# A change to a kernel

A Trainium2 kernel in raw Bass. Each change is traced through the code before it is run; then its result is given, and at the end why.

## The inputs

From the reference program:

~~~python
kernel_name = 'mk_macaron_d2_jaxref_r8_693ff9'
~~~

The reference program's inputs, by name, type and shape:

~~~text
L0_attn_hidden_states: float32 [4, 1024, 128]
L0_attn_in_proj_w: float32 [512, 128]
L0_attn_out_proj_w: float32 [128, 256]
L0_attn_conv_w_f: float32 [256, 4]
L0_attn_conv_b_f: float32 [256]
L0_attn_x_proj_w_f: float32 [40, 256]
L0_attn_dt_proj_w_f: float32 [256, 8]
L0_attn_dt_proj_b_f: float32 [256]
L0_attn_A_log_f: float32 [256, 16]
L0_attn_D_f: float32 [256]
L0_attn_conv_w_r: float32 [256, 4]
L0_attn_conv_b_r: float32 [256]
L0_attn_x_proj_w_r: float32 [40, 256]
L0_attn_dt_proj_w_r: float32 [256, 8]
L0_attn_dt_proj_b_r: float32 [256]
L0_attn_A_log_r: float32 [256, 16]
L0_attn_D_r: float32 [256]
L0_ffn_Wr1: float32 [128, 32]
L0_ffn_br1: float32 [32]
L0_ffn_Wr2: float32 [32, 8]
L0_ffn_br2: float32 [8]
L0_ffn_Ws1: float32 [128, 512]
L0_ffn_bs1: float32 [512]
L0_ffn_Ws2: float32 [512, 128]
L0_ffn_bs2: float32 [128]
L0_ffn_We1: float32 [8, 128, 512]
L0_ffn_be1: float32 [8, 512]
L0_ffn_We2: float32 [8, 512, 128]
L0_ffn_be2: float32 [8, 128]
L1_attn_w_in: float32 [384, 128]
L1_attn_b_in: float32 [384]
L1_attn_w_out: float32 [128, 128]
L1_attn_b_out: float32 [128]
L1_ffn_w1_w: float32 [512, 128]
L1_ffn_w1_s: float32 [512]
L1_ffn_w2_w: float32 [512, 128]
L1_ffn_w2_s: float32 [512]
L1_ffn_h1_w: float32 [512, 512]
L1_ffn_h1_s: float32 [512]
L1_ffn_h2_w: float32 [512, 512]
L1_ffn_h2_s: float32 [512]
L1_ffn_w3_w: float32 [128, 512]
L1_ffn_w3_s: float32 [128]
~~~

## The kernel

This version passes the check below. Parts that the changes do not touch are left out, as marked.

~~~python
from contextlib import ExitStack
import numpy as np
import concourse.bass as bass
from concourse import mybir
F32 = mybir.dt.float32
F32R = mybir.dt.float32r
ACT = mybir.ActivationFunctionType
ALU = mybir.AluOpType
AX = mybir.AxisListType.X
P = 128
NBATCH, SEQ = 4, 1024
TOKENS = NBATCH * SEQ
TILES = TOKENS // P
BLK = 512
NBLK = TOKENS // BLK
TPB = BLK // P
EPS = 1e-5
def wait(eng, sem, value):
    if not isinstance(value, int) or value > 0:
        eng.wait_ge(sem, value)
class Chain:
    def __init__(self, eng, sem, base=0):
        self.eng, self.sem, self.base, self.n = eng, sem, base, 0
# ... lines 24 to 29 left out
class Phase:
    def __init__(self, nc, ctx, tag):
        self.nc, self.ctx, self.tag, self.sems = nc, ctx, tag, []
    def sb(self, name, shape, dt=F32):
        return self.ctx.enter_context(self.nc.sbuf_tensor(f"{self.tag}_{name}", shape, dt))
    def ps(self, name, shape, dt=F32):
        return self.ctx.enter_context(self.nc.psum_tensor(f"{self.tag}_{name}", shape, dt))
    def sem(self, name):
        s = self.ctx.enter_context(self.nc.semaphore(f"{self.tag}_{name}"))
        self.sems.append(s)
        return s
# ... lines 41 to 43 left out
        last = [n for n in nums if n + 1 not in nums]
# ... lines 45 to 52 left out
        last = dve.bn_stats(stats[:, t, :], x_tile(t))
# ... lines 54 to 57 left out
        last = dve.bn_aggr(mv[:, t, :], stats[:, t, :])
    return last
class Returned:
    def __init__(self, nc, ctx, tag, run, landed):
# ... lines 62 to 65 left out
        self.wab = ctx.enter_context(nc.sbuf_tensor(f"{tag}_wab", [P, 2, TILES], F32))
# ... lines 67 to 74 left out
    def weigh(self, act, ring, b, c, s_weighed):
        if c == 0:
            act.wait_ge(self.landed[b % 4], 32 * TPB * (self.run * NBLK // 4 + b // 4 + 1))
        for t in range(TPB):
            n = b * TPB + t
            at = (c * TPB + t) * P
            last = act.activation(ring[:, b % 4, at:at + P], ring[:, b % 4, at:at + P], ACT.Copy,
                                  scale=self.wab[:, c, n:n + 1])
# ... lines 83 to 93 left out
    def combine(self, dve, ring, s_read, x, b, ch):
        dve.wait_ge(self.landed[b % 4], 32 * TPB * (self.run * NBLK // 4 + b // 4 + 1))
        for c in range(2):
            for t in range(TPB):
                n = b * TPB + t
                xt = x[:, n * P:(n + 1) * P]
                at = (c * TPB + t) * P
# ... lines 101 to 107 left out
def moe_ffn(nc, tag, x, ident, w, rows, tail, loads=None):
    E = 8
    KC = 4
# ... lines 111 to 122 left out
    with ExitStack() as ctx:
        ph = Phase(nc, ctx, tag)
        sb, sem = ph.sb, ph.sem
# ... lines 126 to 130 left out
        C, at = {}, 0
# ... lines 132 to 134 left out
        NWG, NXG, NYT, NXN, NOB, NOA = 4, 3, 3, 4, 5, 5
# ... lines 136 to 170 left out
        U = ph.ps("U", [P, 4, BLK])
        Y = ph.ps("Y", [P, 2, BLK])
        R = ph.ps("R", [P, BLK])
        T = ph.ps("T", [P, BLK])
# ... lines 175 to 206 left out
        GROUPS = {(1, 2): (0, 1), (1, 3): (1, 3), (2, 0): (3, 4), (2, 1): (4, 5), (2, 2): (5, 6), (2, 3): (6, 8),
# ... lines 208 to 212 left out
        with nc.Block() as block:
# ... lines 214 to 231 left out
            def _(pe):
                def norm_T(b):
# ... lines 234 to 236 left out
                    for t in range(TPB):
                        c = slice(t * P, (t + 1) * P)
                        mm = pe.transpose(U[:, b % 2, c], xn[:, b % NXN, c], ident[:])
# ... lines 240 to 248 left out
                def logits(b):
                    pe.wait_ge(s_r1, b + 1)
                    for t in range(TPB):
                        at = (b * TPB + t) * E
                        mm = pe.matmul(T[:, at:at + P], r1[:, b % 2, t * P:(t + 1) * P], wr[:, 0:P],
# ... lines 254 to 280 left out
                def down(u):
# ... lines 282 to 288 left out
                    for k in range(KC):
# ... lines 290 to 293 left out
                        mm = pe.matmul(Y[:, q, :], w2h[:, v, c], hl[:, q, k, :], start=False, stop=(k == KC - 1))
                    mm.then_inc(s_dn, 1)
                def out_T(u):
                    pe.wait_ge(s_ye, u + 1)
                    wait(pe, s_yo, u)
                    for t in range(TPB):
                        c = slice(t * P, (t + 1) * P)
                        mm = pe.transpose(R[:, c], ysb[:, u % 2, c], ident[:])
                    mm.then_inc(s_yT, 1)
                def rows_T(j):
# ... lines 304 to 309 left out
                    for t in range(TPB):
                        c = slice(t * P, (t + 1) * P)
                        mm = pe.transpose(T[:, c], xg[:, j % NXG, c], ident[:])
# ... lines 313 to 402 left out
            def _(dve):
# ... lines 404 to 494 left out
                    dve.tensor_scalar(widx[:], ejc[:], C["part"], None, ALU.add).then_inc(s_ej, 1)
                def hot(q):
                    at = slice(q * TPB, (q + 1) * TPB)
# ... lines 498 to 597 left out
            def _(pool):
                def rstd_of(b):
                    at = slice(b * TPB, (b + 1) * TPB)
# ... lines 601 to 643 left out
def ternary_ffn(nc, tag, x, ident, w, stores=None, back=None):
    KC = 4
# ... lines 646 to 648 left out
    with ExitStack() as ctx:
        ph = Phase(nc, ctx, tag)
        sb, sem = ph.sb, ph.sem
        NW = 2 + KC + KC + 1
# ... lines 653 to 665 left out
        U = ph.ps("U", [P, 4, BLK])
        Y = ph.ps("Y", [P, 2, BLK])
        T = ph.ps("T", [P, 2, BLK])
# ... lines 669 to 708 left out
        with nc.Block() as block:
# ... lines 710 to 720 left out
            def _(pe):
# ... lines 722 to 726 left out
                def stage(i, s, a, first=False, after=None):
# ... lines 728 to 730 left out
                    for k in range(KC):
# ... lines 732 to 739 left out
                        else:
# ... lines 741 to 743 left out
                            for c in range(KC):
# ... lines 745 to 747 left out
                                mm = passes(U[:, n % 4, :], 2 + KC * (s - 1) + c, k, a, hh[:, a, src, c, :],
                                            hl[:, a, src, c, :], c == 0, c == KC - 1)
                            mm.then_inc(s_up, 1)
                def output(i, a):
                    wait(pe, s_yc, 2 * (i - 1) + a + 1)
                    for c in range(KC):
                        pe.wait_ge(s_hl, i * NHID + hid(2, a, c) + 1)
                        mm = passes(Y[:, a, :], NW - 1, c, a, hh[:, a, 0, c, :], hl[:, a, 0, c, :],
                                    c == 0, c == KC - 1)
                    mm.then_inc(s_y, 1)
                def norm_T(i, a):
                    pe.wait_ge(s_xn, 2 * i + a + 1)
                    wait(pe, s_x, 2 * (i - 1))
                    for t in range(TPB):
                        mm = pe.transpose(T[:, a, t * P:(t + 1) * P], xn[:, a, t, :], ident[:])
                    mm.then_inc(s_xT, 1)
                def sum_T(i, a):
                    pe.wait_ge(s_yc, 2 * i + a + 1)
                    pe.wait_ge(s_xl, 2 * (i + 1) + a + 1)
                    for t in range(TPB):
                        mm = pe.transpose(T[:, a, t * P:(t + 1) * P], outT[:, a, t * P:(t + 1) * P], ident[:])
                    mm.then_inc(s_aT, 1)
# ... lines 770 to 793 left out
            def _(act):
                def split_x(i, a):
                    act.wait_ge(s_xT, 2 * i + a + 1)
                    wait(act, s_up, (i - 1) * NPROD + first_prod[0, a] + 2 * KC)
                    act.activation(xh[:, a, :], T[:, a, :], ACT.Copy).then_inc(s_xh, 1)
                def high(i, a, k):
                    act.wait_ge(s_ud, i * DVE_READS + KC * a + k + 1)
                    act.activation(hh[:, a, 0, k, :], hf[:, k, :], ACT.Copy).then_inc(s_hh, 1)
                def split(n):
                    act.wait_ge(s_wst[n % 4], 16 * (n // 4 + 1))
                    act.activation(wh[:, n, :], wst[:, n % 4, :], ACT.Copy).then_inc(s_wsc, 1)
                def stage(i, s, a, first=False):
                    for k in range(KC):
# ... lines 807 to 816 left out
                        else:
                            act.activation(raw[:, k, :], U[:, n % 4, :], ACT.Gelu, scale=sc).then_inc(s_raw, 1)
# ... lines 819 to 851 left out
            def _(dve):
# ... lines 853 to 872 left out
                def stage(i, s, a, first=False, ch=None):
                    for k in range(KC):
                        h = hid(s, a, k)
                        if s == 0:
# ... lines 877 to 880 left out
                            dve.scalar_tensor_tensor(hf[:, k, :], U[:, (n + 1) % 4, :],
                                                     scal[:, KC + k:KC + k + 1], raw[:, k, :],
                                                     ALU.mult, ALU.mult).then_inc(s_ud, 1)
# ... lines 884 to 909 left out
                def update(i, a):
                    dve.wait_ge(s_aT, 2 * i + a + 1)
                    xb = x[:, bass.ds((2 * i + a) * BLK, BLK)]
                    dve.scalar_tensor_tensor(xb, T[:, a, :], 0.5, xb, ALU.mult, ALU.add).then_inc(s_x, 1)
# ... lines 914 to 916 left out
                def pair(i, first=False, ch=None):
                    if ch is None:
                        ch = Chain(dve, s_gch, 2 + 2 * i + (NBLK if back else 0))
                    for a in range(2):
                        stage(i, 0, a, first, ch)
                        if not first:
                            update(i - 1, a)
# ... lines 924 to 954 left out
                update(NPAIR - 1, 0)
                update(NPAIR - 1, 1)
# ... lines 957 to 989 left out
def mamba(nc, tag, x, ident, w, back):
    NS = 16
    DBC = 2 * 2 * NS
    DBL = DBC + 8
    HALF = 2
    NCH = SEQ // BLK
    TPS = SEQ // P
    PADW = 3
    TAPS = 4
    UB = NS * HALF
# ... lines 1000 to 1012 stand in the diff
                    7: ("dt", 0, 0), 9: ("dt", 1, 0), 10: ("T", 0, 1), 12: ("x", 0, 1), 14: ("x", 1, 1)}
# ... lines 1014 to 1020 stand in the diff
            uses.update({0: ("dt", 0, b + 1), (8 if t == 3 else 7): ("dt", 1, b + 1)})
        if b + 2 < NB and t < 2:
            uses.update({1: ("x", 0, b + 2), 3: ("x", 1, b + 2), 10: ("xp", 0, b + 2)})
        if b + 2 < NB and t >= 2:
# ... lines 1025 to 1030 stand in the diff
    def silus_of(b):
        if b == -1:
            return {}
        if b == 0:
            return {2: (1, None), 12: (2, 0)}
        t = b % 4
        if not has_scan(b):
            return {}
# ... lines 1039 to 1045 stand in the diff
    def slot_of(b, lag, kind):
        use = lambda v: uses_of(b).get(v - lag)
        return lambda v: use(v) if use(v) and use(v)[0] == kind else None
    with ExitStack() as ctx:
        ph = Phase(nc, ctx, tag)
        sb, sem = ph.sb, ph.sem
        wi = sb("wi", [P, 512])
        wzh, wzl = sb("wzh", [P, 256], F32R), sb("wzl", [P, 256], F32R)
        wch, wcl = sb("wch", [P, 2, TAPS, 256], F32R), sb("wcl", [P, 2, TAPS, 256], F32R)
        vecs = sb("vecs", [P, 3, 2, HALF])
        xpw = sb("xpw", [P, 2, HALF, DBL])
        dtw = sb("dtw", [DBL, 2, HALF, P])
        alog, aneg = sb("alog", [P, 2, HALF, NS]), sb("aneg", [P, 2, HALF, NS])
        wo = sb("wo", [P, HALF, P])
        sel = sb("sel", [P, NS, P], F32R)
# ... lines 1061 to 1066 left out
        zs = sb("zs", [P, HALF, NCH, BLK])
        xs = sb("xs", [P, 4, HALF, BLK])
        dbl = sb("dbl", [DBL, 2, BLK])
        bcs = sb("bcs", [P, 4, BLK], F32R)
        dt, u = sb("dt", [P, 2, HALF, BLK]), sb("u", [P, 2, HALF, BLK])
        ROUNDS = UB // RING
        HW = BLK + ROUNDS
# ... lines 1074 to 1079 stand in the diff
        diag = sb("diag", [P, 2, HALF, P])
        ring = sb("ring", [P, 4, 2 * BLK])
        Y = ph.ps("Y", [P, HALF, BLK])
        BX = ph.ps("BX", [P, 2 + BRING, BLK])
        O = ph.ps("O", [P, BLK])
        crow = nc.dram_tensor(f"{tag}_crow", (4, NS, BLK), F32, kind="Internal").ap()
# ... lines 1086 to 1091 left out
        s_O, s_Od, s_Oa = sem("O"), sem("Od"), sem("Oa")
        s_xs, s_zs = sem("xs"), sem("zs")
        s_dbl, s_bcs, s_crow = sem("dbl"), sem("bcs"), sem("crow")
        s_ab, s_ee, s_uu, s_ln, s_um = sem("ab"), sem("ee"), sem("uu"), sem("ln"), sem("um")
        s_sr, s_co = sem("sr"), sem("co")
# ... lines 1097 to 1102 stand in the diff
        s_ye, s_g = sem("ye"), sem("g")
        GROUPS = (slice(0, TPB), slice(TPB, TPS)) + tuple(slice(i * TPS, (i + 1) * TPS) for i in range(1, NBATCH))
        RETURNS = {(0, 4): (2, None), (1, 6): (3, 2), (2, 6): (4, None), (3, 10): (5, 3),
                   (4, 10): (6, None), (5, 10): (7, 4)}
# ... lines 1107 to 1112 stand in the diff
        def window(b, g):
            _, d, _ = place(b)
            r = g // RING
            first = b % 2 == 0
            start = (ROUNDS - r if first else 0) if d == 0 else (r if first else ROUNDS)
            carry = BLK - 1 + ROUNDS - r if d == 0 else r
            return g % RING, slice(start, start + BLK), slice(carry, carry + 1)
        def row_bank(Q):
            return (0, 4, 1)[Q % BRING]
        def half_bank(Q):
            return 2 + Q % 2
        def both_banks(Q):
            first, second = half_bank(Q), row_bank(Q)
            if second > first:
                return BX[:, first:second + 1:second - first, :]
            return BX[:, first:(second - 1 if second else None):second - first, :]
        def chunk(c):
            return slice(c * BLK, (c + 1) * BLK)
        def padded(c, shift=0):
            return slice(PADW + c * BLK + shift, PADW + (c + 1) * BLK + shift)
        with nc.Block() as block:
            @block.sync
            def _(sp):
                sp.dma_start(wi[:], w["in_proj"]).then_inc(s_ldw, 16)
# ... lines 1137 to 1139 left out
                sp.dma_start(sels, w["bc_sel"][:, 0:NS, :]).then_inc(s_sel, 16)
                for b in range(NB):
                    sp.wait_ge(s_crow, 16 * (b + 1))
                    for v in range(NS):
                        wait(sp, s_hc, 2 * (b * NS + v - RING) + 2)
                        sp.dma_start(cb[:, v % RING, :], crow[b % 4, v:v + 1, :].partition_broadcast(P))\
                          .then_inc(s_cb[v % RING], 16)
            @block.tensor
# ... lines 1148 to 1154 stand in the diff
                    wait(pe, s_scan, 2 * (Q - BRING) + 2)
# ... lines 1156 to 1164 stand in the diff
                    wait(pe, s_Od, through("D", b, v - 1))
                    wait(pe, s_Oa, through("A", b, v - 1))
                    if kind == "T":
                        pe.wait_ge(s_xn, 2 * i + c + 1)
                        for t in range(TPB):
                            mm = pe.transpose(O[:, t * P:(t + 1) * P], xn[:, t, :], ident[:])
                    elif kind == "x":
                        f = slice(part * P, (part + 1) * P)
                        for s in range(TAPS):
                            k = TAPS - 1 - s
                            at = padded(c, s if e else -s)
                            pe.matmul(O[:], wch[:, e, k, f], xh[:, at], start=s == 0, stop=False)
                            pe.matmul(O[:], wcl[:, e, k, f], xh[:, at], start=False, stop=False)
                            mm = pe.matmul(O[:], wch[:, e, k, f], xl[:, at], start=False, stop=s == TAPS - 1)
                    elif kind == "z":
                        f = slice(part * P, (part + 1) * P)
                        pe.matmul(O[:], wzh[:, f], xh[:, padded(c)], start=True, stop=False)
                        pe.matmul(O[:], wzl[:, f], xh[:, padded(c)], start=False, stop=False)
                        mm = pe.matmul(O[:], wzh[:, f], xl[:, padded(c)], start=False, stop=True)
                    elif kind == "xp":
                        if tb == 0:
                            pe.wait_ge(s_Oa, through("A", b, v - 1))
                        else:
                            pe.wait_ge(s_xs, tb)
                        for h in range(HALF):
                            mm = pe.matmul(O[0:DBL, :], xpw[:, e, h, :], xs[:, tb % 4, h, :],
                                           start=h == 0, stop=h == 1)
# ... lines 1192 to 1197 stand in the diff
                            for h in range(HALF):
                                mm = pe.matmul(O[:, t * P:(t + 1) * P], ys[:, h, c, t * P:(t + 1) * P],
                                               wo[:, h, :], start=h == 0, stop=h == 1)
                    mm.then_inc(s_O, 1)
                def open_y(b):
# ... lines 1203 to 1205 left out
                    elif b % 4 == 1:
                        pe.wait_ge(s_ye, 4 * i + 2)
                    elif b % 4 == 2:
# ... lines 1209 to 1211 left out
                    for h in range(HALF):
                        pe.matmul(Y[:, h, :], diag[:, d, h, :], xs[:, b % 4, h, :], start=True, stop=False)
                        if d == 1:
                            pe.matmul(Y[:, h, :], ident[:], ys[:, h, c, :], start=False, stop=False)
                def add_y(b, v):
                    if v == 0:
                        open_y(b)
# ... lines 1219 to 1225 stand in the diff
                    if b == -1:
                        pe.wait_ge(s_pad, 4)
                    if b == 0:
                        pe.wait_ge(s_pre, 3)
                        rows(0, 0)
                        rows(0, 1)
                    for v in range(NS):
                        if (b, v) == (-1, 1):
                            pe.wait_ge(s_wl, 2)
                        if (b, v) == (-1, 5):
                            pe.wait_ge(s_ld, 16 * len(LOADS))
                        if has_scan(b):
# ... lines 1238 to 1243 stand in the diff
                        add_y(b, NS - 1)
            @block.scalar
            def _(act):
                nc.scalar.preload_act_table_set("silu_and_others")
                act.wait_ge(s_cst, 4)
                act.activation(xh[:, 0:PADW], pads[:], ACT.Copy).then_inc(s_pad, 1)
                act.activation(xl[:, 0:PADW], pads[:], ACT.Copy).then_inc(s_pad, 1)
                act.activation(xh[:, PADW + SEQ:], pads[:], ACT.Copy).then_inc(s_pad, 1)
                act.activation(xl[:, PADW + SEQ:], pads[:], ACT.Copy).then_inc(s_pad, 1)
                act.wait_ge(s_ldw, 32)
                act.activation(wzh[:], wi[:, 256:512], ACT.Copy).then_inc(s_wh, 1)
                def normalize(tb):
                    i, _, c = place(tb)
                    act.wait_ge(s_rstd, i + 2 if i else c + 1)
                    for t in range(TPB):
                        tile = i * TPS + c * TPB + t
                        last = act.activation(xn[:, t, :], x[:, tile * P:(tile + 1) * P], ACT.Identity,
                                              bias=mv[:, tile, 1:2], scale=rstd[:, tile:tile + 1])
                    last.then_inc(s_xn, 1)
                act.wait_ge(s_wc, 1)
                act.activation(wcv[0], taps, ACT.Copy).then_inc(s_wh, 1)
# ... lines 1265 to 1268 left out
                def o_read(b, v, use):
                    kind, part, tb = use
                    i, e, c = place(tb)
                    if kind == "out":
                        return
                    act.wait_ge(s_O, through("O", b, v))
                    if kind == "T":
                        act.activation(xh[:, padded(c)], O[:], ACT.Copy).then_inc(s_xh, 1)
                    elif kind == "x" and tb == 0:
                        act.activation(xs[:, 0, part, :], O[:], ACT.Silu, bias=vecs[:, 0, 0, part:part + 1])\
                           .then_inc(s_Oa, 1)
                        if part == 1:
                            act.wait_ge(s_Oa, through("A", b, v))
                            nc.scalar.preload_act_table_set("natural_log_exp_and_others")
                            act.activation(aneg[:], alog[:], ACT.Exp).then_inc(s_aexp, 1)
                    elif kind == "x":
                        act.activation(xs[:, tb % 4, part, :], O[:], ACT.Copy).then_inc(s_Oa, 1)
# ... lines 1286 to 1291 stand in the diff
                        act.activation(bcs[0:DBC, tb % 4, :], O[0:DBC, :], ACT.Copy).then_inc(s_Oa, 1)
                    else:
                        m = 2 * tb + part
                        bias = vecs[:, 1, e, part:part + 1]
                        act.activation(ab[:], O[:], ACT.Abs, bias=bias).then_inc(s_ab, 1)
                        wait(act, s_dt, m - 1)
                        act.activation(rl[:, part, :], O[:], ACT.Relu, bias=bias).then_inc(s_Oa, 1)
                def softplus(use):
                    kind, part, tb = use
                    m = 2 * tb + part
                    act.wait_ge(s_ab, m + 1)
                    wait(act, s_co, m)
                    act.activation(ee[:], ab[:], ACT.Exp, scale=-1.0).then_inc(s_ee, 1)
# ... lines 1305 to 1311 left out
                def store_c(use):
                    kind, part, tb = use
                    act.wait_ge(s_dbl, tb + 1)
                    act.dma_start(crow[tb % 4], dbl[NS:2 * NS, tb % 2, :]).then_inc(s_crow, 16)
                def silus(b, v, tb, zb):
                    nc.scalar.preload_act_table_set("silu_and_others")
                    act.wait_ge(s_Oa, through("A", b, v - 1))
                    if tb is not None:
                        _, e, _ = place(tb)
                        for h in range(HALF):
                            last = act.activation(xs[:, tb % 4, h, :], xs[:, tb % 4, h, :], ACT.Silu,
# ... lines 1323 to 1328 left out
                def decay(b, v):
                    if b * NS + v >= NB * NS:
                        return
                    b, v = b + v // NS, v % NS
                    _, d, _ = place(b)
                    if v == 0:
                        act.wait_ge(s_dt, 2 * (b + 1))
                    for h in range(HALF):
                        G = b * UB + 2 * v + h
# ... lines 1338 to 1343 stand in the diff
                    for h in range(HALF):
                        act.activation(ys[:, h, c, :], Y[:, h, :], ACT.Copy).then_inc(s_ye, 1)
                for b in range(-1, NB + 1):
                    uses, silu = uses_of(b), silus_of(b)
                    if b == 0:
# ... lines 1349 to 1351 left out
                    for v in range(NS):
# ... lines 1353 to 1357 left out
                        if b > 0 and slot_of(b, -2, "T")(v):
# ... lines 1359 to 1361 left out
                            back.weigh(act, ring, 1, 1, s_weighed)
                        if (b, v) == (-1, 8):
                            normalize(1)
                        if v - 1 in uses:
# ... lines 1366 to 1371 stand in the diff
                            store_c(uses[v - 2])
                        if v in silu:
                            silus(b, v, *silu[v])
            @block.vector
            def _(dve):
# ... lines 1377 to 1388 left out
                def gate(b):
                    i, _, c = place(b)
                    dve.wait_ge(s_y, UB * (b + 1))
                    dve.wait_ge(s_zs, 2 * i + 2)
                    for h in range(HALF):
                        dve.tensor_tensor(ys[:, h, c, :], zs[:, h, c, :], Y[:, h, :], ALU.mult).then_inc(s_g, 1)
                def product(G):
                    return BX[:, row_bank(G // 2) if G % 2 else half_bank(G // 2), :]
                def scan(G):
# ... lines 1398 to 1404 stand in the diff
                        init = 0.0
                    else:
                        dve.wait_ge(s_scan, G - UB + 1)
                        init = H[:, s, carry]
# ... lines 1409 to 1411 left out
                    dve.tensor_tensor_scan(out, a, bb, init, ALU.mult, ALU.add).then_inc(s_scan, 1)
                dve.wait_ge(s_ldw, 32)
                for k in range(2 * TAPS):
                    last = dve.tensor_tensor(taps[:, k, :], taps[:, k, :], wi[:, 0:256], ALU.mult)
                last.then_inc(s_wc, 1)
                dve.wait_ge(s_wh, 2)
                dve.tensor_tensor(wzl[:], wi[:, 256:512], wzh[:].bitcast(F32), ALU.subtract).then_inc(s_wl, 1)
# ... lines 1419 to 1421 left out
                for b in range(-1, NB + 1):
                    uses = uses_of(b)
                    for v in range(NS):
                        if has_scan(b):
                            Q = b * NS + v
                            if v == 0 and Q:
                                scan(2 * Q - 2)
# ... lines 1429 to 1439 stand in the diff
                            if Q == NB * NS - 1:
                                scan(2 * Q)
                                scan(2 * Q + 1)
                        if (b, v) in RETURNS:
# ... lines 1444 to 1449 left out
                        if slot_of(b, 2, "T")(v):
                            c = place(uses[v - 2][2])[2]
                            dve.wait_ge(s_xh, through("D", b, v - 2) - sum(
                                k == "out" for bb, vv, k in ORDER if (bb, vv) <= (b, v - 2)))
                            dve.tensor_tensor(xl[:, padded(c)], O[:], xh[:, padded(c)].bitcast(F32), ALU.subtract)\
                               .then_inc(s_Od, 1)
                        if slot_of(b, 2, "out")(v):
                            i, _, c = place(uses[v - 2][2])
                            dve.wait_ge(s_O, through("O", b, v - 2))
                            xb = x[:, i * SEQ + c * BLK:i * SEQ + (c + 1) * BLK]
                            dve.tensor_tensor(xb, xb, O[:], ALU.add).then_inc(s_Od, 1)
                        if b < 0:
# ... lines 1462 to 1475 left out
                            if slot_of(b, 6, "dt")(v):
                                _, part, _ = uses[v - 6]
                                dve.wait_ge(s_dt, part + 1)
                                dve.tensor_tensor(u[:, 0, part, :], dt[:, 0, part, :], xs[:, 0, part, :],
                                                  ALU.mult).then_inc(s_u, 1)
                        if (b, v) == (-1, 3):
# ... lines 1482 to 1484 left out
                            for e in range(2):
                                for h in range(HALF):
                                    last = dve.tensor_scalar(diag[:, e, h, :], ident[:], vecs[:, 2, e, h:h + 1], None,
                                                             ALU.mult)
# ... lines 1489 to 1493 left out
                            dve.tensor_scalar(sel[DBC:P].rearrange("p (a n) c -> p a (n c)", a=RING), zeros,
                                              0.0, None, ALU.mult).then_inc(s_rest, 1)
                            dve.tensor_scalar(bcs[DBC:P], zeros, 0.0, None, ALU.mult).then_inc(s_rest, 1)
                            dve.wait_ge(s_aexp, 1)
                            dve.tensor_scalar(aneg[:], aneg[:], -1.0, None, ALU.mult).then_inc(s_pre, 1)
            @block.gpsimd
            def _(pool):
# ... lines 1501 to 1505 left out
                def root(n):
# ... lines 1507 to 1512 left out
                    pool.tensor_tensor(mv[:, t, 1], mv[:, t, 0], rstd[:, t], ALU.mult).then_inc(s_ve, 1)
                    pool.wait_ge(s_ve, 3 * n + 3)
                    pool.tensor_scalar(mv[:, t, 1], mv[:, t, 1], -1.0, None, ALU.mult).then_inc(s_rstd, 1)
# ... lines 1516 to 1526 left out
                for b in range(-1, NB):
                    uses = uses_of(b)
                    for v in range(NS):
# ... lines 1530 to 1533 left out
                        if has_scan(b):
                            for h in range(HALF):
                                G = b * UB + 2 * v + h
                                pool.wait_ge(s_scan, G + 1)
                                pool.wait_ge(s_cb[v % RING], 16 * (b * (NS // RING) + v // RING + 1))
                                wait(pool, s_y, G - HCRING + 1)
                                s, span, _ = window(b, G % UB)
                                pool.tensor_tensor(hc[:, G % HCRING, :], H[:, s, span], cb[:, v % RING, :],
                                                   ALU.mult).then_inc(s_hc, 1)
                        if slot_of(b, 2, "xp")(v):
                            tb = uses[v - 2][2]
                            pool.wait_ge(s_Oa, through("A", b, v - 2))
                            lo = slice(0, 2 * NS)
                            pool.tensor_tensor(bcs[lo, tb % 4, :], dbl[lo, tb % 2, :],
                                               bcs[lo, tb % 4, :].bitcast(F32), ALU.subtract).then_inc(s_bcs, 1)
                        if b < 0:
                            continue
                        if slot_of(b, 6, "dt")(v):
                            _, part, tb = uses[v - 6]
                            pool.wait_ge(s_dt, 2 * tb + part + 1)
                            pool.tensor_tensor(u[:, tb % 2, part, :], dt[:, tb % 2, part, :], xs[:, tb % 4, part, :],
                                               ALU.mult).then_inc(s_u, 1)
                        if slot_of(b, 5, "dt")(v):
                            _, part, tb = uses[v - 5]
                            pool.wait_ge(s_sr, 2 * tb + part + 1)
                            pool.wait_ge(s_co, 2 * tb + part + 1)
                            pool.tensor_tensor(dt[:, tb % 2, part, :], rl[:, part, :], um[:, part, :],
                                               ALU.subtract).then_inc(s_dt, 1)
                        if slot_of(b, 4, "dt")(v):
                            _, part, tb = uses[v - 4]
                            pool.wait_ge(s_um, 2 * tb + part + 1)
                            pool.tensor_tensor(um[:, part, :], um[:, part, :], ee[:], ALU.subtract).then_inc(s_co, 1)
                        if slot_of(b, 3, "dt")(v):
                            _, part, tb = uses[v - 3]
                            pool.wait_ge(s_ln, 2 * tb + part + 1)
                            pool.tensor_tensor(rl[:, part, :], rl[:, part, :], ln[:], ALU.add).then_inc(s_sr, 1)
        ph.clear()
def attention(nc, tag, x, ident, w):
    GROUPS, GH = 4, 4
    HD = 8
    ROWS = P // GH
# ... lines 1575 to 1577 left out
    GV = 2 * GH * VW
    PR = 2 * GH
    SU = [(t, c, j) for t, c in ((3, 0), (2, 0), (0, 0), (1, 0), (4, 0), (5, 0), (5, 1), (6, 0), (4, 1), (6, 1),
                                 (7, 0), (7, 1)) for j in range(GH)]
    STEPS = [(c, kt) for c in range(NCH) for kt in range(TPB * (c + 1))]
    NS, NT = len(SU), len(STEPS)
# ... lines 1584 to 1591 left out
        uses = {}
# ... lines 1593 to 1621 left out
        return sum(int(WEIGHT[w](u[0])) for g, v, u in LIST[stage] if keep(g, v))
# ... lines 1623 to 1630 left out
    def through(w, stage, i, g, v):
        if g >= SLOTS[stage][0]:
            return base(w, stage, i) + total(w, stage, lambda gg, vv: (gg, vv) <= (g, v))
        prev = {"first": "pre", "mid": "mid", "last": "mid", "tail": "last"}[stage]
        last = SLOTS[prev][-1]
        return base(w, stage, i) - total(w, prev, lambda gg, vv: gg == last and vv > v)
# ... lines 1637 to 1660 left out
    with ExitStack() as ctx:
        ph = Phase(nc, ctx, tag)
        sb, sem = ph.sb, ph.sem
        NW = 2 * GROUPS
# ... lines 1665 to 1669 left out
        bias, scale, low = sb("bias", [P, NW]), sb("scale", [P, NW]), sb("low", [P, NW])
# ... lines 1671 to 1682 left out
        Q, K = sb("Q", [P, GROUPS, SEQ], F32R), sb("K", [P, GROUPS * GH, SEQ], F32R)
# ... lines 1684 to 1694 left out
        M = ph.ps("M", [P, BLK])
# ... lines 1696 to 1702 left out
        s_S, s_max = sem("S"), sem("max")
        s_mx, s_sp = sem("mx"), sem("sp")
        s_T, s_exp, s_pm = sem("T"), sem("exp"), sem("pm")
# ... lines 1706 to 1719 left out
        with nc.Block() as block:
# ... lines 1721 to 1725 left out
            def _(pe):
# ... lines 1727 to 1737 left out
                def exp_unit(stage, i, g, v, j):
                    c, kt = STEPS[v]
                    r = max(0, kt - TPB * c)
                    if kt == 0 and j == 0:
                        pe.wait_ge(s_Md, through("D", stage, i, g, 1) if c else through("D", stage, i, g - 1, 7))
# ... lines 1743 to 1762 left out
                def m_use(stage, i, g, v, use):
                    kind, rel, n, c = use
                    G = (i + rel) * GROUPS + n
                    if early(v):
                        if kind == "K" and c == 0:
                            pe.wait_ge(s_Md, through("D", stage, i, g, v - 1))
# ... lines 1769 to 1772 left out
                    wait(pe, s_Md, through("D", stage, i, g, v - 1))
                    if v != -1:
                        wait(pe, s_Ma, through("A", stage, i, g, v - 1))
                    if kind in ("max", "norm", "xT", "oT"):
# ... lines 1777 to 1787 left out
                        for t in range(TPB):
                            mm = pe.transpose(M[:, tile(t)], src[t], ident[:])
                    elif kind in ("Q", "K"):
                        k = n if kind == "Q" else GROUPS + n
                        mm = passes(M[:], wh[:, k, :], wl[:, k, :], xh[:, chunk(c)], xl[:, chunk(c)])
                    elif kind == "V":
                        f = slice(n * GV, (n + 1) * GV)
                        for t in range(TPB):
                            tt = tile(TPB * c + t)
                            mm = passes(M[:, t * GV:(t + 1) * GV], xh[:, tt], xl[:, tt],
                                        wvh[:, f], wvl[:, f])
                    else:
                        for t in range(TPB):
                            mm = pe.matmul(M[:, tile(t)], oT[:, c, tile(t)], wo[:], start=True, stop=True)
                    mm.then_inc(s_M, 1)
# ... lines 1803 to 1828 left out
            def _(act):
                act.wait_ge(s_ld, 16 * len(LOADS))
                act.activation(wh[:], wst[:], ACT.Copy).then_inc(s_wh, 1)
# ... lines 1832 to 2074 left out
def macaron_program(nc, hidden, identity, out, moe, mam, tern, att):
    PAD = 2 * TPB
    with ExitStack() as ctx:
        x = ctx.enter_context(nc.sbuf_tensor("x", [P, (TILES + PAD) * P], F32))
        ident = ctx.enter_context(nc.sbuf_tensor("ident", [P, P], F32))
# ... lines 2080 to 2117 left out
def moe_layout(inp):
    g = lambda n: inp["L0_ffn_" + n]
    E, H, HID = g("be2").shape[0], g("Wr1").shape[1], g("Ws1").shape[1]
# ... lines 2121 to 2173 left out
def attention_layout(inp):
    g = lambda n: inp["L1_attn_" + n]
    w_in, b_in = g("w_in"), g("b_in")
    HEADS, HD, GH, ROWS = 16, 8, 4, 32
    GROUPS = HEADS // GH
    wqk = np.zeros((P, 2, GROUPS, GH, ROWS), np.float32)
    bqk, low = np.zeros((2, GROUPS, GH, ROWS), np.float32), np.zeros((2, GROUPS, GH, ROWS), np.float32)
    scale = np.ones((2, GROUPS, GH, ROWS), np.float32)
    for kind in range(2):
        w = w_in[kind * P:(kind + 1) * P].T.reshape(P, GROUPS, GH, HD)
        b = b_in[kind * P:(kind + 1) * P].reshape(GROUPS, GH, HD)
        for part in range(3):
# ... lines 2186 to 2190 left out
    scale[0] = np.float32(1.0 / np.sqrt(HD))
# ... lines 2192 to 2209 left out
        return nc.dram_tensor(name, a.shape, mybir.dt.from_np(a.dtype), kind="ExternalInput").ap()
# ... lines 2211 to 2218 left out
~~~

## The check

Each version is built for the chip and then run in the instruction-level simulator with its race detector on. The run must end, and the outputs must be finite and agree with the reference within bounds. A version can fail by a data race, a semaphore race, a deadlock, NaN or inf, wrong values, a read of memory that it has not written, or a refusal by the build. The simulator fills memory that was never written with NaN and refuses most reads of bytes that still belong to an earlier tile. The race detector takes semaphore waits and drains, with what follows from them, as order. Queue order serves between TensorE's matmuls and transposes, except in the row-tile case below; on another engine it does not order a compute instruction's write after an earlier compute instruction's read, whatever the distance. It also counts as data races, when nothing orders them, two engines on one PSUM bank and 32-partition quadrant, reads included; two matmuls from different row tiles of one tiling mode into one bank and quadrant; and two Pool instructions in which different Q7 cores both read or both write the same 16 partitions, the cores being counted from each operand's start partition. A wait on an engine's compute instruction covers its earlier compute instructions. Most reads of SBUF or PSUM bytes last written under another tensor's name are refused, padding included.

## Change 1, to the kernel above

~~~diff
--- before.py
+++ after.py
@@ -1000,13 +1000,18 @@
     NB = 2 * NCH * NBATCH
     RING = 4
     ARING = 8
-    HCRING = 8
+    HCRING = 6
     BRING = 3
     LEAD = 3
     def place(b):
         return b // 4, (0, 0, 1, 1)[b % 4], (0, 1, 1, 0)[b % 4]
     def has_scan(b):
         return 0 <= b < NB
+    BY_PE = (8, 10, 12, 14)
+    def on_pe(Q):
+        return Q >= NS and Q % NS in BY_PE
+    def made_by(pe, Q):
+        return sum(on_pe(q) == pe for q in range(Q + 1))
     def uses_of(b):
         if b == -1:
             return {0: ("T", 0, 0), 1: ("x", 0, 0), 2: ("x", 1, 0), 5: ("xp", 0, 0),
@@ -1014,7 +1019,7 @@
         if b == 0:
             return {3: ("xp", 0, 1), 5: ("dt", 0, 1), 6: ("x", 0, 2), 7: ("dt", 1, 1), 8: ("x", 1, 2),
                     10: ("z", 0, 0), 11: ("z", 1, 0),
-                    13: ("xp", 0, 2)}
+                    13: ("xp", 0, 2), 14: ("uT", 0, 1)}
         t = b % 4
         uses = {}
         if b + 1 < NB:
@@ -1025,6 +1030,10 @@
             uses.update({2: ("T", 0, b + 2), 5: ("x", 0, b + 2), 6: ("x", 1, b + 2), 11: ("xp", 0, b + 2)})
         if has_scan(b) and t < 2:
             uses.update({5: ("z", 0, b), 6: ("z", 1, b)})
+        if has_scan(b):
+            uses.update({2 if t < 2 else 1: ("uT", 1, b), 4 if t < 2 else 3: ("bT", 0, b)})
+        if b + 1 < NB:
+            uses[14] = ("uT", 0, b + 1)
         if t in (0, 3):
             uses[4 if b == NB else 12 if t == 0 else 13] = ("out", 0, b - 1)
         return uses
@@ -1039,7 +1048,8 @@
         if t < 2:
             return {8: (b + 2 if b + 2 < NB else None, b)}
         return {9: (b + 2, None)} if b + 2 < NB else {}
-    COUNTED = {"O": ("T", "x", "z", "xp", "dt", "out"), "D": ("T", "out"), "A": ("x", "z", "xp", "dt")}
+    COUNTED = {"O": ("T", "x", "z", "xp", "dt", "out", "uT", "bT"), "D": ("T", "out"),
+               "A": ("x", "z", "xp", "dt", "uT", "bT")}
     ORDER = [(b, v, u[0]) for b in range(-1, NB + 1) for v, u in sorted(uses_of(b).items())]
     def through(what, b, v):
         return sum(k in COUNTED[what] for bb, vv, k in ORDER if (bb, vv) <= (b, v))
@@ -1074,6 +1084,7 @@
         dA = sb("dA", [P, ARING, BLK])
         H, hc = sb("H", [P, RING, HW]), sb("hc", [P, HCRING, BLK])
         cb = sb("cb", [P, RING, BLK])
+        uT = sb("uT", [P, HALF, BLK])
         ab, ee, ln, uu = (sb(n, [P, BLK]) for n in ("ab", "ee", "ln", "uu"))
         um, rl = sb("um", [P, HALF, BLK]), sb("rl", [P, HALF, BLK])
         ys = sb("ys", [P, HALF, NCH, BLK])
@@ -1097,6 +1108,7 @@
         s_dt, s_u = sem("dt"), sem("u")
         s_rest = sem("rest")
         s_B = sem("B")
+        s_dg, s_tx = sem("dg"), sem("tx")
         s_cb = [sem(f"cb{r}") for r in range(RING)]
         s_dA, s_bx, s_scan = sem("dA"), sem("bx"), sem("scan")
         s_hc, s_y = sem("hc"), sem("y")
@@ -1107,6 +1119,7 @@
         ROOTS = {(1, 10): 2, (3, 14): 3, (5, 14): 4}
         LOADS = ((vecs[:], w["vecs"]), (xpw[:], w["x_proj"]), (dtw[:], w["dt_proj"]), (alog[:], w["A_log"]),
                  (wo[:], w["out_proj"]))
+        bT = alog[:].rearrange("p e h n -> p (e h n)")
         sels = dA[0:DBC, 0:RING, :].rearrange("p a (n c) -> p (a n) c", c=P)
         taps = hc[:, 0:4, :].rearrange("p a (e c) -> p (a e) c", c=256)
         wcv = [t[:].rearrange("p e k c -> p (e k) c") for t in (wch, wcl)]
@@ -1148,7 +1161,7 @@
             def _(pe):
                 def rows(b, v):
                     Q = b * NS + v
-                    if Q >= NB * NS:
+                    if Q >= NB * NS or on_pe(Q):
                         return
                     if Q % NS == 0:
                         pe.wait_ge(s_bcs, Q // NS + 1)
@@ -1156,9 +1169,22 @@
                     if Q == 0:
                         pe.wait_ge(s_rest, 2)
                     if Q % NS == 2:
-                        pe.wait_ge(s_bx, 2 * Q - 2)
+                        pe.wait_ge(s_bx, 2 * made_by(False, Q - 2))
                     pe.matmul(BX[:, row_bank(Q), :], sel[:, Q % NS, :], bcs[:, Q // NS % 4, :], start=True, stop=True)\
                       .then_inc(s_B, 1)
+                def by_diagonal(b, v):
+                    Q = b * NS + v
+                    if not on_pe(Q):
+                        return
+                    pe.wait_ge(s_dg, made_by(True, Q))
+                    pe.wait_ge(s_Oa, through("A", b, 4))
+                    pe.wait_ge(s_scan, 2 * Q - 3)
+                    for h in range(HALF):
+                        out = BX[:, row_bank(Q) if h else half_bank(Q), :]
+                        for t in range(TPB):
+                            at = slice(t * P, (t + 1) * P)
+                            mm = pe.matmul(out[:, at], uT[:, h, at], wi[:, at], start=True, stop=True)
+                    mm.then_inc(s_tx, 1)
                 def o_use(b, v, use):
                     kind, part, tb = use
                     i, e, c = place(tb)
@@ -1192,6 +1218,16 @@
                     elif kind == "dt":
                         pe.wait_ge(s_dbl, tb + 1)
                         mm = pe.matmul(O[:], dtw[:, e, part, :], dbl[:, tb % 2, :], start=True, stop=True)
+                    elif kind == "uT":
+                        pe.wait_ge(s_u, 2 * tb + part + 1)
+                        for t in range(TPB):
+                            at = slice(t * P, (t + 1) * P)
+                            mm = pe.transpose(O[:, at], u[:, tb % 2, part, at], ident[:])
+                    elif kind == "bT":
+                        pe.wait_ge(s_dbl, tb + 1)
+                        for t in range(TPB):
+                            mm = pe.transpose(O[:, t * NS:(t + 1) * NS], dbl[0:NS, tb % 2, t * P:(t + 1) * P],
+                                              ident[0:NS, 0:NS])
                     else:
                         pe.wait_ge(s_g, 4 * i + (2 if c else 4))
                         for t in range(TPB):
@@ -1219,7 +1255,7 @@
                     for h in range(HALF):
                         g = 2 * v + h
                         pe.wait_ge(s_hc, b * UB + g + 1)
-                        pe.matmul(Y[:, h, :], ident[:], hc[:, g % HCRING, :],
+                        pe.matmul(Y[:, h, :], ident[:], hc[:, (b * UB + g) % HCRING, :],
                                   start=False, stop=v == NS - 1).then_inc(s_y, 1)
                 for b in range(-1, NB + 1):
                     uses = uses_of(b)
@@ -1238,6 +1274,8 @@
                             rows(b, v + 2)
                         if v in uses:
                             o_use(b, v, uses[v])
+                        if has_scan(b) and v + 1 < NS:
+                            by_diagonal(b, v + 1)
                         if has_scan(b) and v:
                             add_y(b, v - 1)
                     if has_scan(b):
@@ -1286,6 +1324,10 @@
                     elif kind == "z":
                         wait(act, s_g, 4 * i)
                         act.activation(zs[:, part, c, :], O[:], ACT.Copy).then_inc(s_Oa, 1)
+                    elif kind == "uT":
+                        act.activation(uT[:, part, :], O[:], ACT.Copy).then_inc(s_Oa, 1)
+                    elif kind == "bT":
+                        act.activation(bT, O[:, 0:TPB * NS], ACT.Copy).then_inc(s_Oa, 1)
                     elif kind == "xp":
                         wait(act, s_crow, 16 * tb)
                         act.activation(dbl[:, tb % 2, :], O[0:DBL, :], ACT.Copy).then_inc(s_dbl, 1)
@@ -1338,6 +1380,16 @@
                         wait(act, s_scan, G - ARING + 1)
                         act.activation(dA[:, G % ARING, :], dt[:, b % 2, h, :], ACT.Exp,
                                        scale=aneg[:, d, h, v:v + 1]).then_inc(s_dA, 1)
+                def diagonal(b, v):
+                    Q = b * NS + v
+                    if not on_pe(Q):
+                        return
+                    act.wait_ge(s_Oa, through("A", b, 4))
+                    wait(act, s_tx, made_by(True, Q) - 1)
+                    for t in range(TPB):
+                        last = act.activation(wi[:, t * P:(t + 1) * P], ident[:], ACT.Copy,
+                                              scale=bT[:, t * NS + v:t * NS + v + 1])
+                    last.then_inc(s_dg, 1)
                 def drain_y(b):
                     _, _, c = place(b)
                     act.wait_ge(s_y, UB * (b + 1))
@@ -1366,6 +1418,8 @@
                             o_read(b, v - 1, uses[v - 1])
                         if has_scan(b):
                             decay(b, v + LEAD)
+                            if v + 2 < NS:
+                                diagonal(b, v + 2)
                         if slot_of(b, 2, "dt")(v):
                             softplus(uses[v - 2])
                         if slot_of(b, 2, "xp")(v):
@@ -1398,7 +1452,10 @@
                     b, g = G // UB, G % UB
                     _, d, _ = place(b)
                     dve.wait_ge(s_dA, G + 1)
-                    dve.wait_ge(s_bx, G + 1)
+                    if on_pe(G // 2):
+                        dve.wait_ge(s_tx, made_by(True, G // 2))
+                    else:
+                        dve.wait_ge(s_bx, 2 * made_by(False, G // 2))
                     wait(dve, s_hc, G - RING + 1)
                     s, span, carry = window(b, g)
                     if b % 2 == 0:
@@ -1429,11 +1486,14 @@
                                 scan(2 * Q - 1)
                             if v == 0:
                                 dve.wait_ge(s_u, 2 * (b + 1))
-                            dve.wait_ge(s_B, Q + 1)
-                            wait(dve, s_scan, 2 * Q - 3)
-                            dve.tensor_tensor(both_banks(Q), u[:, b % 2, :, :],
-                                              BX[:, row_bank(Q), :].unsqueeze(1).broadcast_to([P, HALF, BLK]),
-                                              ALU.mult).then_inc(s_bx, 2)
+                            if not on_pe(Q):
+                                dve.wait_ge(s_B, made_by(False, Q))
+                                if Q and on_pe(Q - 1):
+                                    dve.wait_ge(s_tx, made_by(True, Q - 1))
+                                wait(dve, s_scan, 2 * Q - 3)
+                                dve.tensor_tensor(both_banks(Q), u[:, b % 2, :, :],
+                                                  BX[:, row_bank(Q), :].unsqueeze(1).broadcast_to([P, HALF, BLK]),
+                                                  ALU.mult).then_inc(s_bx, 2)
                             if v:
                                 scan(2 * Q - 2)
                                 scan(2 * Q - 1)
~~~

### Trace

1. Diff in order.
- `HCRING` goes from 8 to 6. `BY_PE`, `on_pe` and `made_by` are new: steps 8, 10, 12, 14 of blocks 1 to 31.
- `uses_of` gains the O-bank uses `uT` and `bT`, and `COUNTED` counts them under O and A.
- SBUF gains `uT` [P,2,512]. `s_dg` and `s_tx` are new. `bT` is a view of `alog`.
- `rows` skips PE steps and its `s_bx` wait is recounted. `by_diagonal` writes two BX banks.
- `o_use` and `o_read` get branches for `uT` and `bT`. `add_y` indexes `hc` by the global G.
- ACT `diagonal` writes `wi`. `scan` and the DVE product are recounted with `made_by`.

2. Space and ring. `uT` adds 2*512*4 = 4096 bytes and `hc` loses 2*2048 = 4096, so the net is 0. `taps` takes `hc[:, 0:4]`, still inside six slots. Does the reader match the writer at 6? Pool writes slot `G % 6` with G = b*32+2v+h. PE reads `(b * UB + g) % HCRING`, so for b=1, v=0 both give 32%6 = 2. Pool waits `s_y >= G-5`, which is add_y of G-6, the slot's previous reader. These agree. The definition of `zeros` is left out, so its source is not judged.

3. Do slots collide in `uses_of`?
- Block 0 has 3, 5, 6, 7, 8, 10, 11, 13, 14.
- t<2 has 0, 1, 3, 5, 6, 7, 10, new 2, 4, 14, and out at 12 for t=0.
- t>=2 has 0, 2, 5, 6, 7/8, 11, new 1, 3, 14, and out at 13 for t=3.
- Block 31 has 1, 3, 13; block 32 has only 4.

No key is overwritten. `uT` at 14 is read by ACT at step 15, inside the same block.

4. Counts. Each `uT` or `bT` increments `s_O` once and `s_Oa` once, matching `COUNTED`. `s_B` after Q is `made_by(False, Q)`, since `rows` returns for PE steps. The `rows` wait at Q%16==2 was 2Q-2 = 2(Q-1) products, and is now twice the non-PE count through Q-2, the same meaning. `s_tx` rises once per PE step, as does `s_dg`, reaching 124 at most.

5. Operand meaning. The transposes put token on the partition: `uT[token, h, t*128+d]`. `bT` is O[:, 0:64] from `dbl[0:NS]`, the B rows (C is stored from NS:2*NS), so column t*16+v is B of state v. `alog` holds 2*2*16 = 64 fp32 columns, an exact fit. The matmul `uT[:, h, at]` by diagonal `wi[:, at]` gives u[d,token]*B[token], all F32. `product(G)` takes `half_bank` for even G and `row_bank` for odd, as `by_diagonal` writes. Four `start=True` slices share one bank, but the Trainium skill's PSUM page says first_mm clears bits, not data, and nothing accumulates here.

6. First contents of reused buffers. Can ACT overwrite `wi` while it is still read? Its printed readers are the DVE taps, `wzh` on ACT and `wzl` on DVE. DVE takes `s_wh`, then raises `s_wl`; PE waits `s_wl >= 2` at (-1,1), and ACT later waits on `s_O`. The first `wi` overwrite is in block 1, so it is ordered. `alog` is last read for `aneg`: `s_aexp` to DVE, `s_pre` to PE before block 0, then `s_O` to ACT. That closes too.

7. Later overwrites.
- `wi`: `wait(act, s_tx, made_by(True, Q) - 1)` holds until PE has read the previous diagonal.
- `uT[:,0]` for b+1 is written at ACT step 15 after `s_O` for slot 14. PE issued `by_diagonal(b,14)` in step 13, before that transpose, and a wait on a compute instruction covers earlier compute instructions of that engine.
- `uT[:,1]` is written in the next block after the same kind of wait.
- `bT`: diagonal reads it, raises `s_dg`, PE consumes that, then PE's bT transposes raise `s_O`, which ACT awaits.
- `dbl[b%2]` is read at slot 3/4 and rewritten for b+2 after slot 10/11's `s_O`.
- `u` half 1 of block b is read at slot 1/2; Pool rewrites it late in block b+1, behind `s_scan`, which DVE raises after `s_tx`.

8. Are new reads ready? `diagonal` and `by_diagonal` wait `through("A", b, 4)`, which includes uT at 14, uT at 1/2 and bT at 3/4. For uT(0,1) PE waits `s_u >= 3`; dt(0,·,1) sits at 5, so Pool writes u at step 11, and DVE's two earlier increments precede through the scans. bT waits `s_dbl >= b+1`; dbl of block 1 comes from xp at block 0 slot 3.

9. PSUM banks. Take Q=24 (b=1, v=8): half_bank = 2, row_bank = 0. Bank 2 was last used by Q=22, whose half-bank scan is G=44; bank 0 by Q=21, whose scan is G=43. PE waits `s_scan >= 45`, covering both. DVE at step 25 writes banks 3 and 4, last read by scans 46 (Q=23) and 45 (Q=22); `s_scan >= 47` covers both. `rows(26)` into bank 1 waits `s_scan >= 48`, past scan 47 of Q=23. No pair meets.

10. Small transpose and row tiles: 16 partitions at base 0, with ident [16,16], output [128,16]. It follows O's `s_Oa`/`s_Od` waits and the next O use waits for ACT's read, so no matmul in another tiling mode is in flight on that bank unordered.

11. Could it hang? For Q=10 in a block: ACT step 8 needs `s_tx` of step 8, issued by PE at its step 7. That needs `s_dg` from ACT step 6 and the half-bank scan of step 6, in DVE step 7. DVE step 9 waits `s_tx` of 8, then scans 8. Pool step v needs add_y(v-3), issued at PE step v-2. uT at 14 needs Pool step 6 (11 in block 0), whose scan needs rows or diagonals issued earlier. At block b slot 1/2, u half 1 comes from Pool step 13/14 of the previous block. All edges point backwards.

12. Weighing: no fault follows from the printed lines. The riskiest new access is the PE write of two BX banks beside DVE scans; `pe.wait_ge(s_scan, 2 * Q - 3)` closes it. The residue is the unseen `zeros` and left-out readers. The forecast is a pass.

Verdict before the run: it passes the check (chance of passing: 83 in 100).

### Result

The version passed the check. It also gave the right result on a Trainium2 chip.

## Why change 1 passed

A near version failed with a data race:

~~~text
RaceCondition: Single-core race (core 0)
WRITE(a0_hc) without proper synchronization with prior op READ(a0_hc) which is PE instruction #1296, but this WRITE is only synchronized with PE instructions through #1281.
Prior Instruction I-4967 :  PE Matmult wait:S[a0_hc]>=33 out=[dt.float32@a0_Y_set:[[1024, 128], [1, 512]]] in=[dt.float32@a0_hc_set:[[3072, 128], [1, 512]], dt.float32@ident_set:[[128, 128], [1, 128]]] start_tensor_calc=False stop_tensor_calc=False tile_size=(128, 128) tile_position=(0, 0)  update:S[a0_y]++1
[cut]
~~~

From that version to this one:

~~~diff
--- before.py
+++ after.py
@@ -1256,5 +1256,5 @@
                         g = 2 * v + h
                         pe.wait_ge(s_hc, b * UB + g + 1)
-                        pe.matmul(Y[:, h, :], ident[:], hc[:, g % HCRING, :],
+                        pe.matmul(Y[:, h, :], ident[:], hc[:, (b * UB + g) % HCRING, :],
                                   start=False, stop=v == NS - 1).then_inc(s_y, 1)
                 for b in range(-1, NB + 1):
@@ -1489,4 +1489,6 @@
                             if not on_pe(Q):
                                 dve.wait_ge(s_B, made_by(False, Q))
+                                if Q and on_pe(Q - 1):
+                                    dve.wait_ge(s_tx, made_by(True, Q - 1))
                                 wait(dve, s_scan, 2 * Q - 3)
                                 dve.tensor_tensor(both_banks(Q), u[:, b % 2, :, :],
~~~

`HCRING` falls from 8 to 6, and a block has 32 uses of `hc`. Pool writes slot `G % HCRING` with the global G. Formerly `g % HCRING` in PE named the same slot, because 32 % 8 = 0; now 32 % 6 = 2, so in block 1 the local index would differ.

In this version `hc[:, (b * UB + g) % HCRING, :]` names the writer's slot. For G=32 both give 2. Pool's `wait(pool, s_y, G - HCRING + 1)` then covers the previous reader of that slot, G-6.

The near version kept `g % HCRING`. Its message names the PE matmul waiting for `a0_hc` at 33, which is b=1, g=0. It read slot 0, not slot 2, and is the 33rd increment of `s_y`. The message does not print the write; likely it is G=36, slot 0, which waits only for `s_y >= 31` and so leaves that read unordered. The slot read would also hold an older product, so values would be wrong too (not run).

The other differing line, the `s_tx` wait before the DVE product, is not tied to the message; what it alone prevents is not run.

The ring rule comes from the code, the race from the message.

The trace in hindsight. Step 2 decided it: writer and reader agree at modulus 6, and `s_y >= G-5` covers G-6.

False steps. The first three come from the block count: NCH is 1024 / 512 = 2, so NB = 2*2*4 = 16.
- Step 1, "blocks 1 to 31": blocks 1 to 15.
- Step 3, "Block 31 has 1, 3, 13; block 32 has only 4": blocks 15 and 16.
- Step 4, "reaching 124 at most": 4 * 15 = 60.
- Step 9, "`rows(26)` into bank 1 waits `s_scan >= 48`": Q=26 is v=10, a PE step, so `rows` returns; `by_diagonal` writes that bank, after `s_scan >= 49`.

The argument does not depend on them. Step 12 named the BX banks as the riskiest access, while the near failure lay in the ring that step 2 had closed. The steps do not examine the added `s_tx` wait before the DVE product.

Step 2 left `zeros` open; the pass settles it for the check.

To carry over. When a ring's length changes, check that each reader and writer uses the same index, and that a per-block index is still equal to the global one: this holds only while the block's use count is a multiple of the ring length.
